# Issue order of the score and causal-mask matmuls in the TensorE attention score pass

A Trainium2 kernel in raw Bass, reviewed for correctness before it was run.

## The reference

~~~python
import numpy as np
import jax
import jax.numpy as jnp
def _softmax(x, axis=-1):
    return jax.nn.softmax(x, axis=axis)
def _gelu(x):
    return jax.nn.gelu(x, approximate=True)
def _silu(x):
    return jax.nn.silu(x)
def _sigmoid(x):
    return jax.nn.sigmoid(x)
def _layernorm(x, axis=-1, eps=1e-05):
    m = jnp.mean(x, axis=axis, keepdims=True)
    v = jnp.var(x, axis=axis, keepdims=True)
    return (x - m) / jnp.sqrt(v + eps)
def _scatter_add(tgt, idx, src, axis=0):
    return tgt.at[idx].add(src)
def _segment_sum(src, seg, n):
    return jax.ops.segment_sum(src, seg, n)
kernel_name = 'mk_seq_postln_d1_jaxref_r8_6d6125'
def setup_inputs(seed: int=0):
    np.random.seed(seed)
    _w = jnp.asarray
    def _L0_attn_setup():
        import jax, jax.numpy as jnp
        import numpy as np
        DIM = 128
        N_HEADS = 16
        HEAD_DIM = DIM // N_HEADS
        B, T = (2, 256)
        ROPE_THETA = 32.0
        EPS = 1e-06
        def precompute_freqs_1d(dim, seq_len, theta):
            freqs = theta ** (-jnp.arange(0, dim, 2, dtype=jnp.float32) / dim)
            t = jnp.arange(seq_len, dtype=jnp.float32)
            ang = t[:, None] * freqs[None, :]
            return (jnp.cos(ang), jnp.sin(ang))
        def _rms_norm(t, w):
            var = jnp.mean(t * t, axis=-1, keepdims=True)
            return t * jax.lax.rsqrt(var + EPS) * w
        def _rope(q, k, cos, sin):
            cos = cos[None, None]
            sin = sin[None, None]
            q1, q2 = jnp.split(q, 2, axis=-1)
            k1, k2 = jnp.split(k, 2, axis=-1)
            q_out = jnp.concatenate([q1 * cos - q2 * sin, q2 * cos + q1 * sin], axis=-1)
            k_out = jnp.concatenate([k1 * cos - k2 * sin, k2 * cos + k1 * sin], axis=-1)
            return (q_out, k_out)
        key = jax.random.key(seed)
        k1, k2, k3, k4, k5 = jax.random.split(key, 5)
        x = jax.random.normal(k1, (B, T, DIM), dtype=jnp.float32)
        w_qkv = jax.random.normal(k2, (3 * DIM, DIM), dtype=jnp.float32) * DIM ** (-0.5)
        w_proj = jax.random.normal(k3, (DIM, DIM), dtype=jnp.float32) * DIM ** (-0.5)
        q_norm_w = 1.0 + 0.1 * jax.random.normal(k4, (HEAD_DIM,), dtype=jnp.float32)
        k_norm_w = 1.0 + 0.1 * jax.random.normal(k5, (HEAD_DIM,), dtype=jnp.float32)
        return {'x': x, 'w_qkv': w_qkv, 'w_proj': w_proj, 'q_norm_w': q_norm_w, 'k_norm_w': k_norm_w}
    _L0_attn_in = _L0_attn_setup()
    def _L0_ffn_setup():
        import jax, jax.numpy as jnp
        import numpy as np
        B, T, D = (2, 128, 128)
        H, DK, K = (8, 128, 8)
        NKEYS = 32
        NEXP = NKEYS * NKEYS
        def _rmsnorm(x, w, eps=1e-06):
            inv = jax.lax.rsqrt(jnp.mean(x * x, axis=-1, keepdims=True) + eps)
            return x * inv * w
        key = jax.random.key(seed)
        ks = jax.random.split(key, 5)
        return {'x': jax.random.normal(ks[0], (B, T, D), jnp.float32), 'w_q': jax.random.normal(ks[1], (H * 2 * DK, D), jnp.float32) * 0.02, 'keys': jax.random.normal(ks[2], (H, NKEYS, 2, DK), jnp.float32) * 0.02, 'expert_down': jax.random.normal(ks[3], (NEXP, D), jnp.float32) * 0.02, 'expert_up': jax.random.normal(ks[4], (NEXP, D), jnp.float32) * 0.02, 'norm_w': jnp.ones((D,), jnp.float32)}
    _L0_ffn_in = _L0_ffn_setup()
    _d = {'L0_attn_x': _L0_attn_in['x'], 'L0_attn_w_qkv': _L0_attn_in['w_qkv'], 'L0_attn_w_proj': _L0_attn_in['w_proj'], 'L0_attn_q_norm_w': _L0_attn_in['q_norm_w'], 'L0_attn_k_norm_w': _L0_attn_in['k_norm_w'], 'L0_ffn_w_q': _L0_ffn_in['w_q'], 'L0_ffn_keys': _L0_ffn_in['keys'], 'L0_ffn_expert_down': _L0_ffn_in['expert_down'], 'L0_ffn_expert_up': _L0_ffn_in['expert_up'], 'L0_ffn_norm_w': _L0_ffn_in['norm_w']}
    _x0 = _d['L0_attn_x']
    _d['L0_attn_x'] = jax.random.normal(jax.random.fold_in(jax.random.key(seed), 1), (16, 512, 128), dtype=_x0.dtype)
    del _x0
    return _d
def reference(L0_attn_x, L0_attn_w_qkv, L0_attn_w_proj, L0_attn_q_norm_w, L0_attn_k_norm_w, L0_ffn_w_q, L0_ffn_keys, L0_ffn_expert_down, L0_ffn_expert_up, L0_ffn_norm_w):
    def _L0_attn_ref(x, w_qkv, w_proj, q_norm_w, k_norm_w):
        import jax, jax.numpy as jnp
        import numpy as np
        DIM = 128
        N_HEADS = 16
        HEAD_DIM = DIM // N_HEADS
        B, T = (2, 256)
        ROPE_THETA = 32.0
        EPS = 1e-06
        def precompute_freqs_1d(dim, seq_len, theta):
            freqs = theta ** (-jnp.arange(0, dim, 2, dtype=jnp.float32) / dim)
            t = jnp.arange(seq_len, dtype=jnp.float32)
            ang = t[:, None] * freqs[None, :]
            return (jnp.cos(ang), jnp.sin(ang))
        def _rms_norm(t, w):
            var = jnp.mean(t * t, axis=-1, keepdims=True)
            return t * jax.lax.rsqrt(var + EPS) * w
        def _rope(q, k, cos, sin):
            cos = cos[None, None]
            sin = sin[None, None]
            q1, q2 = jnp.split(q, 2, axis=-1)
            k1, k2 = jnp.split(k, 2, axis=-1)
            q_out = jnp.concatenate([q1 * cos - q2 * sin, q2 * cos + q1 * sin], axis=-1)
            k_out = jnp.concatenate([k1 * cos - k2 * sin, k2 * cos + k1 * sin], axis=-1)
            return (q_out, k_out)
        Bc, Tc, C = x.shape
        scale = HEAD_DIM ** (-0.5)
        qkv = x @ w_qkv.T
        qkv = qkv.reshape(Bc, Tc, 3, N_HEADS, HEAD_DIM).transpose(2, 0, 3, 1, 4)
        q, k, v = (qkv[0], qkv[1], qkv[2])
        q = _rms_norm(q, q_norm_w)
        k = _rms_norm(k, k_norm_w)
        cos, sin = precompute_freqs_1d(HEAD_DIM, Tc, ROPE_THETA)
        q, k = _rope(q, k, cos, sin)
        attn = jnp.einsum('bhqd,bhkd->bhqk', q, k) * scale
        causal = jnp.triu(jnp.ones((Tc, Tc), dtype=bool), k=1)
        attn = jnp.where(causal, -jnp.inf, attn)
        attn = jax.nn.softmax(attn, axis=-1)
        out = jnp.einsum('bhqk,bhkd->bhqd', attn, v)
        out = out.transpose(0, 2, 1, 3).reshape(Bc, Tc, C)
        return out @ w_proj.T
    def _L0_ffn_ref(x, w_q, keys, expert_down, expert_up, norm_w):
        import jax, jax.numpy as jnp
        import numpy as np
        B, T, D = (2, 128, 128)
        H, DK, K = (8, 128, 8)
        NKEYS = 32
        NEXP = NKEYS * NKEYS
        def _rmsnorm(x, w, eps=1e-06):
            inv = jax.lax.rsqrt(jnp.mean(x * x, axis=-1, keepdims=True) + eps)
            return x * inv * w
        b, t, d = x.shape
        xn = _rmsnorm(x, norm_w)
        q = (xn @ w_q.T).reshape(b, t, H, 2, DK)
        sim1 = jnp.einsum('bthd,hkd->bthk', q[..., 0, :], keys[:, :, 0, :])
        sim2 = jnp.einsum('bthd,hkd->bthk', q[..., 1, :], keys[:, :, 1, :])
        s1, i1 = jax.lax.top_k(sim1, K)
        s2, i2 = jax.lax.top_k(sim2, K)
        all_idx = (i1[..., :, None] * NKEYS + i2[..., None, :]).reshape(b, t, H, K * K)
        all_sc = (s1[..., :, None] + s2[..., None, :]).reshape(b, t, H, K * K)
        fs, pk = jax.lax.top_k(all_sc, K)
        fi = jnp.take_along_axis(all_idx, pk, axis=-1)
        wd = expert_down[fi]
        wu = expert_up[fi]
        hidden = jax.nn.gelu(jnp.einsum('btd,bthkd->bthk', xn, wd), approximate=False)
        hidden = hidden * jax.nn.relu(fs)
        return jnp.einsum('bthk,bthkd->btd', hidden, wu)
    x = L0_attn_x
    x = _layernorm(x + _L0_attn_ref(x, L0_attn_w_qkv, L0_attn_w_proj, L0_attn_q_norm_w, L0_attn_k_norm_w), axis=-1)
    x = _layernorm(x + _L0_ffn_ref(x, L0_ffn_w_q, L0_ffn_keys, L0_ffn_expert_down, L0_ffn_expert_up, L0_ffn_norm_w), axis=-1)
    return x
_drawn_inputs = setup_inputs
def setup_inputs(seed=0):
    import zlib
    import numpy as np
    out = dict(_drawn_inputs(seed))
    spreads = {'L0_ffn_norm_w': (1.0, 0.6)}
    factors = {'L0_attn_q_norm_w': 4.07,
     'L0_attn_k_norm_w': 3.513,
     'L0_ffn_w_q': 8.0,
     'L0_ffn_keys': 8.0,
     'L0_ffn_expert_down': 8.0,
     'L0_ffn_expert_up': 8.0}
    for name, (base, spread) in spreads.items():
        noise = np.random.default_rng([zlib.crc32(name.encode()), seed]).standard_normal(out[name].shape)
        drawn = base * np.exp(spread * noise) if base else spread * noise
        out[name] = jnp.asarray(drawn.astype(out[name].dtype))
    for name, factor in factors.items():
        out[name] = (out[name] * factor).astype(out[name].dtype)
    return out
~~~

## The kernel before

This version passed the check below.

Parts that the change does not touch are left out, as marked.

~~~python
import concourse.bass as bass
from concourse import mybir
from contextlib import ExitStack
from itertools import islice
class Signal:
    def __init__(self, sem, per_batch, seed=0):
        self.sem, self.per_batch, self.seed = sem, per_batch, seed
    def value(self, b, n):
        assert self.seed + n >= 1 or (isinstance(b, int) and b * self.per_batch + self.seed + n >= 1)
        return b * self.per_batch + (self.seed + n)
def attention_then_peer_layer(nc, x, w_qkv, w_proj, q_norm_w, k_norm_w, w_q, keys, expert_down, expert_up,
                              norm_w, rope_table, out):
    fp32, bf16, fp16, u16, i32 = (
        mybir.dt.float32, mybir.dt.bfloat16, mybir.dt.float16, mybir.dt.uint16, mybir.dt.int32)
    ALU, ACT, AX = mybir.AluOpType, mybir.ActivationFunctionType, mybir.AxisListType
    P = 128
    BATCH, T, D = x.shape
    NT = T // P
    NH, HD = 16, 8
    NPAIR = NH // 2
    SLOTS = 8
    SCALE = float(HD) ** -0.5
    H, NK, TOPK = keys.shape[0], keys.shape[1], 8
    NEXP = expert_down.shape[0]
    NHI = NEXP // P
    NCAND = 20
    SAFE_SCORE = 64.0
    LN_EPS, RMS_EPS = 1e-5, 1e-6
    NEG = -1e30
    KC_AT = [0, 512, 1024, 896]
    PCOLS = 1280
    UNITS = 5 * 2
    NG = NH // 4
    ctx = ExitStack()
    with ctx:
        def sb(name, shape, dt):
            return ctx.enter_context(nc.sbuf_tensor(name, shape, dt))
        def pb(name):
            return ctx.enter_context(nc.psum_tensor(name, [P, 512], fp32))
        def sem(name):
            return ctx.enter_context(nc.semaphore(name))
# ... lines 42 to 124 left out
        S = [pb("S0"), pb("S1")]
        OV = pb("OV")
        A = pb("A")
        F = [pb("F0"), pb("F1")]
        G = [pb("G0"), pb("G1")]
# ... lines 130 to 134 left out
        ROOT_STEPS = 11
# ... lines 136 to 197 left out
        A_USES = [(f"o{g}", [(o_done, g + 1)]) for g in range(NG)]
        A_USES += [("oTn", [(oTn_done, 1)]), ("proj", [(ln1, 1)])]
        C_USES = [("xT", [(xT_done, 1)])]
# ... lines 201 to 203 left out
        F_USES = [("xn", [(xn_done, 1)])]
# ... lines 205 to 234 left out
        SCORES = [[(0, 0, 0)], [(0, 1, 0), (0, 3, 384)], [(0, 2, 0), (1, 2, 256)],
                  [(1, 0, 0)], [(1, 1, 0), (1, 3, 384)]]
        SIMS_UNIT = 4
        SELECTION_STEP = 34
        WEIGHT_STEPS = list(range(1, 9)) + list(range(13, 29))
# ... lines 240 to 285 left out
        def _(pool):
# ... lines 287 to 303 left out
            pool.wait_ge(const_done, 9)
            def rotate(b, half):
                pool.wait_ge(qn_done.sem, qn_done.value(b, half + 1))
                pool.wait_ge(stack_done.sem, stack_done.value(b, half))
                for i in range(2):
                    for dst, tab in ((qk_a, cosw), (qk_u, sinw)):
                        w = tab[:, 2 * half + i].unsqueeze(2).to_broadcast([P, 2, NH, HD])
                        pool.tensor_tensor(dst[:, :, i], qk_n[:, :, i], w, ALU.mult).then_inc(rope_done.sem, 1)
                pool.wait_ge(rope_done.sem, rope_done.value(b, 4 * half + 4))
                a, u, r = (x[:, :, :, :, :].rearrange("p s t h d -> p (s t h) d") for x in (qk_a, qk_u, qk_r))
                pool.tensor_tensor(r[:, :, 0:4], a[:, :, 0:4], u[:, :, 4:8], ALU.subtract).then_inc(rot_done.sem, 1)
                pool.tensor_tensor(r[:, :, 4:8], a[:, :, 4:8], u[:, :, 0:4], ALU.add).then_inc(rot_done.sem, 1)
            def split(b, half):
                st = stack[:, :, :, :, :, :].rearrange("p s t h c d -> p (s t h) c d")
                u, r = (x[:, :, :, :, :].rearrange("p s t h d -> p (s t h) d") for x in (qk_u, qk_r))
                pool.wait_ge(first_done.sem, first_done.value(b, half + 1))
                pool.tensor_tensor(u, r, st[:, :, 2, :], ALU.subtract).then_inc(rest_done.sem, 1)
                pool.wait_ge(second_done.sem, second_done.value(b, half + 1))
                pool.tensor_tensor(st[:, 0:32, 4, :], u[:, 0:32], st[:, 0:32, 5, :], ALU.subtract)
                pool.tensor_tensor(st[:, 32:64, 0, :], u[:, 32:64], st[:, 32:64, 5, :], ALU.subtract)\
# ... lines 324 to 357 left out
            def iteration(b, late, older, nxt):
# ... lines 359 to 367 left out
                if nxt is not None:
                    for half in range(2):
                        rotate(nxt, half)
                        split(nxt, half)
                if late is not None:
                    keep_rows(late)
# ... lines 374 to 382 left out
        def _(act):
# ... lines 384 to 399 left out
            def taken_qkv(b, t):
                act.wait_ge(c_ready.sem, c_filled(b, f"qkv{t}"))
                bank = bank_c(f"qkv{t}")
                act.wait_ge(rot_done.sem, rot_done.value(b, t // 2 * 2))
                sides = bank[:, 0:2 * D].rearrange("p (s h d) -> p s h d", s=2, h=NH)
                act.activation(qk_a[:, :, t % 2], sides, ACT.Square)
                act.activation(qk_n[:, :, t % 2], sides, ACT.Copy).then_inc(sq_done.sem, 1)
                act.activation(vp[:, t, :, 0:HD], bank[:, 2 * D:3 * D].rearrange("p (h d) -> p h d", h=NH), ACT.Copy)\
                    .then_inc(v_done.sem, 1)
            def first_parts(b, half):
                st = stack[:, :, :, :, :, :].rearrange("p s t h c d -> p (s t h) c d")
                r = qk_r[:, :, :, :, :].rearrange("p s t h d -> p (s t h) d").unsqueeze(2)\
                    .to_broadcast([P, 64, 3, HD])
                act.wait_ge(rot_done.sem, rot_done.value(b, 2 * half + 2))
                act.activation(st[:, 0:32, 0:3, :], r[:, 0:32], ACT.Copy)
                act.activation(st[:, 32:64, 2:5, :], r[:, 32:64], ACT.Copy).then_inc(first_done.sem, 1)
            def second_parts(b, half):
                st = stack[:, :, :, :, :, :].rearrange("p s t h c d -> p (s t h) c d")
                u = qk_u[:, :, :, :, :].rearrange("p s t h d -> p (s t h) d").unsqueeze(2)\
                    .to_broadcast([P, 64, 2, HD])
                act.wait_ge(rest_done.sem, rest_done.value(b, half + 1))
                act.activation(st[:, 0:32, 3:6:2, :], u[:, 0:32], ACT.Copy)
                act.activation(st[:, 32:64, 1:6:4, :], u[:, 32:64], ACT.Copy).then_inc(second_done.sem, 1)
            def transposed(b, t):
                act.wait_ge(c_ready.sem, c_filled(b, f"Q{t}"))
                act.activation(qT[:, :, t * P:(t + 1) * P], stacked(bank_c(f"Q{t}")), ACT.Copy)\
                    .then_inc(qT_done.sem, 1)
                act.wait_ge(c_ready.sem, c_filled(b, f"K{t}"))
                src = stacked(bank_c(f"K{t}"))
                act.activation(kT[0][0:64, :, t * P:(t + 1) * P], src[0:64], ACT.Copy)
                act.activation(kT[1][64:128, :, t * P:(t + 1) * P], src[64:128], ACT.Copy).then_inc(kT_done.sem, 1)
            def exps(b, g, units):
                act.wait_ge(pv_done.sem, pv_done.value(b, g))
                for u in units:
                    n = g * UNITS + u
                    act.wait_ge(s_ready.sem, s_ready.value(b, n + 1))
                    h = 2 * (u // 5)
                    src = S[n % 2][:, :]
                    if u % 5 == 2:
                        dst = prob[:, h:h + 2, KC_AT[2]:KC_AT[2] + 256]
                        src = src.rearrange("p (h n) -> p h n", h=2)
                    else:
                        h, at = (h + u % 5 // 3, 0 if u % 5 in (0, 3) else 512)
                        dst = prob[:, h, at:at + 512]
                    act.activation(dst, src, ACT.Exp, scale=SCALE).then_inc(exp_done.sem, 1)
            def attended(b, g):
                act.wait_ge(pv_done.sem, pv_done.value(b, g + 1))
                if g:
                    act.wait_ge(a_ready.sem, a_filled(b, f"o{g - 1}"))
                act.activation(oT, OV[:, :], ACT.Copy).then_inc(oT_done.sem, 1)
            def norm1_rows(b):
                act.wait_ge(shift1_done.sem, shift1_done.value(b, 1))
                act.wait_ge(kept.sem, kept.value(b, 0))
                for t in range(NT):
                    last = act.activation(y_new[:, t, :], r1[:, t, :], ACT.Identity, scale=rs[:, 0, t:t + 1],
                                          bias=shift1[:, t:t + 1])
                last.then_inc(ln1.sem, 1)
            def norm2_rows(b):
                act.wait_ge(shift2_done.sem, shift2_done.value(b, 1))
                for t in range(NT):
                    last = act.activation(r2[:, t, :], r2[:, t, :], ACT.Identity, scale=qk_rs[:, t:t + 1],
                                          bias=shift2[:, t:t + 1])
                last.then_inc(out_ready.sem, 1)
            def iteration(b, late, older, oldest, nxt):
                for g in range(NG):
                    if b is not None:
                        exps(b, g, range(4))
                    if g == 0 and oldest is not None:
                        norm2_rows(oldest)
                    if g == 0 and late is not None:
                        norm1_rows(late)
                    if b is not None:
                        if g:
                            attended(b, g - 1)
                        exps(b, g, range(4, SIMS_UNIT + 2))
                    if late is not None and g < 2:
                        similarities(late, 2 + g)
                    if b is not None:
                        exps(b, g, range(SIMS_UNIT + 2, UNITS))
                if b is not None:
                    attended(b, NG - 1)
                if nxt is not None:
                    act.wait_ge(c_ready.sem, c_filled(nxt, "xT"))
                    act.activation(xT[:, :], bank_c("xT")[:, :], ACT.Copy).then_inc(xT_done.sem, 1)
                    taken_qkv(nxt, 0)
                    taken_qkv(nxt, 1)
                if b is not None:
                    act.wait_ge(a_ready.sem, a_filled(b, "oTn"))
                    act.activation(oTn, A[:, :], ACT.Copy).then_inc(oTn_done.sem, 1)
                if late is not None:
                    act.activation(spare_out[:, 0:1], spare_in[:, :], ACT.Gelu)
                if nxt is not None:
                    first_parts(nxt, 0)
                    taken_qkv(nxt, 2)
                    taken_qkv(nxt, 3)
                if late is not None:
                    hidden(late, 0)
                    hidden(late, 1)
                if nxt is not None:
                    second_parts(nxt, 0)
                if late is not None:
                    for c in range(2, NHI):
                        hidden(late, c)
                if nxt is not None:
                    transposed(nxt, 0)
                    transposed(nxt, 1)
                if b is not None:
                    normed(b)
                if nxt is not None:
                    first_parts(nxt, 1)
                if b is not None:
                    similarities(b, 0)
                if nxt is not None:
                    second_parts(nxt, 1)
                if b is not None:
                    similarities(b, 1)
                if nxt is not None:
                    act.activation(spare_out[:, 1:2], spare_in[:, :], ACT.Exp)
                    transposed(nxt, 2)
                    transposed(nxt, 3)
            iteration(None, None, None, None, 0)
            iteration(0, None, None, None, 1)
            iteration(1, 0, None, None, 2)
            iteration(2, 1, 0, None, 3)
            with act.Fori(3, BATCH - 1) as b:
                iteration(b, b - 1, b - 2, b - 3, b + 1)
            iteration(BATCH - 1, BATCH - 2, BATCH - 3, BATCH - 4, None)
            iteration(None, BATCH - 1, BATCH - 2, BATCH - 3, None)
            iteration(None, None, BATCH - 1, BATCH - 2, None)
            norm2_rows(BATCH - 1)
        @block.tensor
        def _(pe):
            pe.wait_ge(w_loaded, 160)
            pe.wait_ge(const_done, 9)
            raw = ([wqkv_raw[:, g, :] for g in range(3)] + [wproj_raw] + [down_raw[:, g, :] for g in range(8)]
                   + [keys_raw[:, c, s, :] for s in range(2) for c in range(2)])
            for bank, quad in zip((S[0], S[1], OV, A), range(4)):
                for i in range(4):
                    last = nc.tensor.transpose(bank[:, i * P:(i + 1) * P], raw[4 * quad + i], ident[:, :])
                last.then_inc(set_tr, 1)
            pe.wait_ge(set_ev, 4)
            for s in range(2):
                for h in range(H):
                    col = (s * H + h) * NK
                    last = nc.tensor.matmul(G[0][:, col:col + NK], wq_raw[:, 2 * h + s, :],
                                            keysT[:, col:col + NK], start=True, stop=True)
            last.then_inc(set_mm, 1)
            pe.wait_ge(set_w, 1)
            pe.wait_ge(bound_steps, 5)
            far_scores = pe.value_load(far[0:1, 0:1], min_val=0, max_val=1)
            def transpose_x(b):
                pe.wait_ge(xa_loaded.sem, xa_loaded.value(b, 16))
                wait_c_empty(pe, b, "xT")
                for t in range(NT):
                    last = nc.tensor.transpose(bank_c("xT")[:, t * P:(t + 1) * P], xa[:, t, :], ident[:, :])
                last.then_inc(c_ready.sem, 1)
            def project_qkv(b, t):
                if t == 0:
                    pe.wait_ge(xT_done.sem, xT_done.value(b, 1))
                wait_c_empty(pe, b, f"qkv{t}")
                nc.tensor.matmul(bank_c(f"qkv{t}")[:, 0:3 * D], xT[:, t * P:(t + 1) * P], wqkvT[:, :], start=True, stop=True)\
                    .then_inc(c_ready.sem, 1)
            def transpose_stack(b, t):
                pe.wait_ge(stack_done.sem, stack_done.value(b, t // 2 + 1))
                for side, use in enumerate("QK"):
                    wait_c_empty(pe, b, f"{use}{t}")
                    st = stack[:, side, t % 2].rearrange("p (j h) s d -> p j (h s d)", h=2)
                    for j in range(NPAIR):
                        last = nc.tensor.transpose(stacked(bank_c(f"{use}{t}"))[:, j, :], st[:, j, :], ident_b[:, :])
                    last.then_inc(c_ready.sem, 1)
            def shift_by_maxima(b):
                pe.wait_ge(kT_done.sem, kT_done.value(b, NT))
                wait_a_empty(pe, b, "o0")
                for t in range(NT):
                    keys_up_to = (t + 1) * P
                    for h in range(NH):
                        n = t * NH + h
                        if n:
                            pe.wait_ge(peak_done.sem, peak_done.value(b, n))
                        nc.tensor.matmul(A[:, 0:keys_up_to], qT[:, h // 2, t * P:keys_up_to],
                                         kT[h % 2][:, h // 2, 0:keys_up_to], start=True, stop=False,
                                         skip_group_check=True)
                        nc.tensor.matmul(A[:, t * P:keys_up_to], causal[:, :], ident_b[:, :], start=False,
                                         stop=True, skip_group_check=True).then_inc(peak_ready.sem, 1)
                pe.wait_ge(peak_done.sem, peak_done.value(b, NT * NH))
                for t in range(NT):
                    pe.wait_ge(shift_steps.sem, shift_steps.value(b, 1 + 4 * (t + 1)))
                    if t:
                        pe.wait_ge(shift_added.sem, shift_added.value(b, t))
                    st = shift.rearrange("p (j h) c d -> p j (h c d)", h=2)
                    for j in range(NPAIR):
                        last = nc.tensor.transpose(stacked(A)[:, j, :], st[:, j, :], ident_b[:, :])
                    last.then_inc(shift_turned.sem, 1)
                pe.wait_ge(shift_added.sem, shift_added.value(b, NT))
            def scores(b, g, units):
                if g == 0:
                    pe.wait_ge(kT_done.sem, kT_done.value(b, NT))
                for u in units:
                    n = g * UNITS + u
                    pe.wait_ge(exp_done.sem, exp_done.value(b, n - 1))
                    j = 2 * g + u // 5
                    bank = S[n % 2]
                    for half, kc, col in SCORES[u % 5]:
                        pe_k = kT[half][:, j, kc * P:(kc + 1) * P]
                        nc.tensor.matmul(bank[:, col:col + T - kc * P], pe_k, qT[:, j, kc * P:T],
                                         start=True, stop=False, skip_group_check=True)
                        last = nc.tensor.matmul(bank[:, col:col + P], ident_b[:, :], causal[:, :],
                                                start=False, stop=True, skip_group_check=True)
                    last.then_inc(s_ready.sem, 1)
            def attend(b, g):
                pe.wait_ge(exp_done.sem, exp_done.value(b, (g + 1) * UNITS))
                pe.wait_ge(oT_done.sem, oT_done.value(b, g))
                if g == 0:
                    pe.wait_ge(ln2.sem, ln2.value(b, 1 - 3 * ln2.per_batch))
                for kc in range(NT):
                    for i in range(4):
                        last = nc.tensor.matmul(
                            OV[32 * i:32 * i + HD + 1, kc * P:T], vp[:, kc, 4 * g + i, :],
                            prob[:, i, KC_AT[kc]:KC_AT[kc] + T - kc * P], start=(kc == 0), stop=(kc == NT - 1),
                            skip_group_check=True)
                last.then_inc(pv_done.sem, 1)
            def transpose_o(b, g):
                pe.wait_ge(oT_done.sem, oT_done.value(b, g + 1))
                wait_a_empty(pe, b, f"o{g}")
                for t in range(NT):
                    last = nc.tensor.transpose(A[:, t * P:(t + 1) * P], oT[:, t * P:(t + 1) * P], ident[:, :])
                last.then_inc(a_ready.sem, 1)
            def turn_outputs(b):
                pe.wait_ge(o_done.sem, o_done.value(b, NG))
                wait_a_empty(pe, b, "oTn")
                for t in range(NT):
                    last = nc.tensor.transpose(A[:, t * P:(t + 1) * P],
                                               o[:, t].rearrange("p h d -> p (h d)"), ident[:, :])
                last.then_inc(a_ready.sem, 1)
            def project_out(b):
                pe.wait_ge(oTn_done.sem, oTn_done.value(b, 1))
                wait_a_empty(pe, b, "proj")
                for t in range(NT):
                    last = nc.tensor.matmul(A[:, t * P:(t + 1) * P], oTn[:, t * P:(t + 1) * P], wprojT[:, :],
                                            start=True, stop=True)
                last.then_inc(a_ready.sem, 1)
            def project_similarities(b, t):
                bank = bank_f(f"sims{t}")
                wait_f_empty(pe, b, f"sims{t}")
                pe.wait_ge(xn_done.sem, xn_done.value(b, 1))
                nc.tensor.matmul(bank[:, :], xn[:, t * P:(t + 1) * P],
                                 simW[:, :, :, :].rearrange("p s h k -> p (s h k)"), start=True, stop=True)\
                    .then_inc(f_ready.sem, 1)
            def transpose_yi(b):
                bank = bank_f("xn")
                pe.wait_ge(yi_done.sem, yi_done.value(b, 1))
                wait_f_empty(pe, b, "xn")
                for t in range(NT):
                    last = nc.tensor.transpose(bank[:, t * P:(t + 1) * P], yi[:, t, :], ident[:, :])
                last.then_inc(f_ready.sem, 1)
            def hidden_products(b):
                for c in range(NHI):
                    bank = bank_f(f"hid{c}")
                    wait_f_empty(pe, b, f"hid{c}")
                    nc.tensor.matmul(bank[:, :], downT[:, c * P:(c + 1) * P], xn[:, :], start=True, stop=True)\
                        .then_inc(f_ready.sem, 1)
            def transpose_selection(b):
                bank = bank_f("sel")
                pe.wait_ge(esel_done.sem, esel_done.value(b, NT))
                wait_f_empty(pe, b, "sel")
                for pair in range(2):
                    two = slice(2 * pair, 2 * pair + 2)
                    nc.tensor.transpose(bank[:, pair * P:(pair + 1) * P],
                                        esel[:, two, :].rearrange("p t k -> p (t k)"), ident[:, :])
                    last = nc.tensor.transpose(bank[:, (2 + pair) * P:(3 + pair) * P],
                                               fsel[:, two].rearrange("p t h k -> p (t h k)"), ident[:, :])
                last.then_inc(f_ready.sem, 1)
            def weights(b, part):
                chunk, quarter = part // 4, part % 4
                pair, bank = chunk // 4, G[chunk % 2]
                if part % 8 == 0:
                    pe.wait_ge(hot_done.sem, hot_done.value(b, part // 8 + 1))
                if quarter == 0:
                    pe.wait_ge(g_free.sem, g_free.value(b, chunk - 1))
                for i in range(8 * quarter, 8 * quarter + 8):
                    t = chunk % 4 * 32 + i
                    for w_part in range(3):
                        last = nc.tensor.matmul(bank[:, 16 * i:16 * i + 16], onehot[:, pair, t, :],
                                                whot[:, t, w_part, :],
                                                start=(w_part == 0), stop=(w_part == 2))
                if quarter == 3:
                    last.then_inc(g_ready.sem, 1)
            def expert_outputs(b):
                pe.wait_ge(g_free.sem, g_free.value(b, 8))
                batches = min(3, BATCH - b) if isinstance(b, int) else 3
                pe.wait_ge(oT_done.sem, oT_done.value(b, NG * batches))
                for t in range(NT):
                    for c in range(NHI):
                        last = nc.tensor.matmul(OV[:, t * P:(t + 1) * P], hid[:, c, t * P:(t + 1) * P],
                                                up[:, c, :], start=(c == 0), stop=(c == NHI - 1))
                last.then_inc(ffn_ready.sem, 1)
            def iteration(b, late, older, nxt, shifted):
                for step in range(NG * UNITS):
                    g, u = step // UNITS, step % UNITS
                    if b is not None:
                        scores(b, g, [u])
                        if u == 1 and g:
                            attend(b, g - 1)
                    if older is not None and step in WEIGHT_STEPS:
                        weights(older, 8 + WEIGHT_STEPS.index(step))
                    if b is not None and u == UNITS - 1 and g:
                        transpose_o(b, g - 1)
                    if late is not None and u == SIMS_UNIT and g < 2:
                        project_similarities(late, 2 + g)
                    if late is not None and step == SELECTION_STEP:
                        transpose_selection(late)
                if b is not None:
                    attend(b, NG - 1)
                if nxt is not None:
                    transpose_x(nxt)
                if b is not None:
                    transpose_o(b, NG - 1)
                if nxt is not None:
                    project_qkv(nxt, 0)
                    project_qkv(nxt, 1)
                if b is not None:
                    turn_outputs(b)
                    project_out(b)
                if nxt is not None:
                    project_qkv(nxt, 2)
                    project_qkv(nxt, 3)
                if older is not None:
                    expert_outputs(older)
                if late is not None:
                    hidden_products(late)
                if nxt is not None:
                    transpose_stack(nxt, 0)
                    transpose_stack(nxt, 1)
                if b is not None:
                    transpose_yi(b)
                    project_similarities(b, 0)
                    project_similarities(b, 1)
                if nxt is not None:
                    transpose_stack(nxt, 2)
                if late is not None:
                    for part in range(0, 4):
                        weights(late, part)
                if nxt is not None:
                    transpose_stack(nxt, 3)
                if late is not None:
                    for part in range(4, 8):
                        weights(late, part)
                if nxt is not None and shifted:
                    shift_by_maxima(nxt)
            def layer(shifted):
                iteration(None, None, None, 0, shifted)
                iteration(0, None, None, 1, shifted)
                iteration(1, 0, None, 2, shifted)
                with nc.Fori(2, BATCH - 1, engines=bass.OrderedEngineSet([pe.engine]), hint_back_edge=True) as b:
                    iteration(b, b - 1, b - 2, b + 1, shifted)
                iteration(BATCH - 1, BATCH - 2, BATCH - 3, None, shifted)
                iteration(None, BATCH - 1, BATCH - 2, None, shifted)
                iteration(None, None, BATCH - 1, None, shifted)
            with pe.If(far_scores == 0):
                layer(False)
            with pe.If(far_scores != 0):
                layer(True)
        @block.vector
        def _(dve):
            for s in seeded:
                dve.sem_inc(s.sem, s.seed)
            spare = (SLOTS - 2) * HD
            rows = stack[:, :, :, :, :, :].rearrange("p s t h c d -> p s (t h) (c d)")
            dve.memset(rows[:, 0, :, spare:], 0.0)
            dve.memset(rows[:, 1, :, spare + 3:], 0.0)
            dve.memset(rows[:, 1, :, spare:spare + 3], 1.0)
            dve.memset(kT[0][64:128, :, :], 0.0)
            dve.memset(kT[1][0:64, :, :], 0.0)
            dve.memset(vp[:, :, :, HD:HD + 1], 1.0)
            dve.wait_ge(w_loaded, 160)
            for tab, k in ((cosw, 0), (sinw, 1)):
                for s in range(2):
                    for half in range(2):
                        dve.scalar_tensor_tensor(
                            tab[:, :, s, 4 * half:4 * half + 4], rope[:, :, k, :], float(HD) ** 0.5,
                            qkw[:, s, 4 * half:4 * half + 4].unsqueeze(1).to_broadcast([P, NT, 4]),
                            ALU.mult, ALU.mult)
            dve.tensor_tensor(qkw_sq, qkw, qkw, ALU.mult).then_inc(bound_steps, 1)
            dve.wait_ge(bound_steps, 1)
            dve.tensor_tensor(pair_sq, qkw_sq[:, :, 0:4], qkw_sq[:, :, 4:8], ALU.max).then_inc(bound_steps, 1)
            dve.wait_ge(bound_steps, 2)
            dve.tensor_tensor(score_sq, pair_sq[:, 0, :], pair_sq[:, 1, :], ALU.mult).then_inc(bound_steps, 1)
            dve.wait_ge(bound_steps, 3)
            dve.tensor_reduce(most_sq, score_sq, AX.X, ALU.max).then_inc(bound_steps, 1)
            dve.wait_ge(bound_steps, 4)
            dve.tensor_scalar(far[:, :], most_sq, (SAFE_SCORE / (SCALE * HD)) ** 2, None, ALU.is_gt)\
                .then_inc(bound_steps, 1)
            dve.wait_ge(bound_steps, 5)
            far_scores = dve.value_load(far[0:1, 0:1], min_val=0, max_val=1)
            dve.wait_ge(set_tr, 4)
            dve.tensor_copy(wqkvT[:, :], S[0][:, 0:3 * P])
            dve.tensor_copy(wprojT[:, :], S[0][:, 3 * P:4 * P]).then_inc(set_ev, 1)
            dve.tensor_copy(downT[:, 0:512], S[1][:, :]).then_inc(set_ev, 1)
            dve.tensor_copy(downT[:, 512:1024], OV[:, :]).then_inc(set_ev, 1)
            dve.tensor_copy(keysT, A[:, :]).then_inc(set_ev, 1)
            dve.wait_ge(set_mm, 1)
            dve.tensor_copy(simW[:, :, :, :].rearrange("p s h k -> p (s h k)"), G[0][:, :]).then_inc(set_w, 1)
            def inverse_root(x, y, t, steps, b, n, beside=()):
                los = iter(beside)
                def step(instruction):
                    instruction.then_inc(steps.sem, 1)
                    for lo in islice(los, 1):
# ... lines 807 to 818 left out
                dve.wait_ge(steps.sem, steps.value(b, n + ROOT_STEPS))
            def squares_summed(b, half):
                groups = qk_a[:, :, :, :, :].rearrange("p s t h d -> p (s t h) d")
                dve.wait_ge(sq_done.sem, sq_done.value(b, 2 * half + 2))
                dve.tensor_reduce(qk_ms[:, AT_QK], groups, AX.X, ALU.add).then_inc(ms_done.sem, 1)
                dve.wait_ge(ms_done.sem, ms_done.value(b, half + 1))
                dve.tensor_scalar(qk_ms[:, AT_QK], qk_ms[:, AT_QK], HD * RMS_EPS, None, ALU.add)\
                    .then_inc(qroot.sem, 1)
            def roots(b, half, cols, beside):
                n = half * (1 + ROOT_STEPS)
                dve.wait_ge(qroot.sem, qroot.value(b, n + 1))
                inverse_root(qk_ms[:, cols], qk_rs[:, cols], qk_t[:, cols], qroot, b, n + 1, beside)
            def normalise(b, half):
                groups = qk_n[:, :, :, :, :].rearrange("p s t h d -> p (s t h) d")
                dve.tensor_tensor(groups, groups, qk_rs[:, AT_QK].unsqueeze(2).to_broadcast([P, 64, HD]),
# ... lines 834 to 1112 left out
_INS = ["L0_attn_x", "L0_attn_w_qkv", "L0_attn_w_proj", "L0_attn_q_norm_w", "L0_attn_k_norm_w", "L0_ffn_w_q",
# ... lines 1114 to 1119 left out
def kernel(**inputs):
# ... lines 1121 to 1127 left out
    args = [nc.dram_tensor(n, a.shape, mybir.dt.from_np(a.dtype), kind="ExternalInput").ap()
            for n, a in arrays.items()]
    out = nc.dram_tensor("out", inputs["L0_attn_x"].shape, mybir.dt.float32, kind="ExternalOutput").ap()
# ... lines 1131 to 1133 left out
~~~

## The change

The score pass fills one PSUM bank per unit with one or two key blocks of `kT` times `qT`, and adds the causal mask to each block's diagonal 128 columns through an identity matmul. The change issues all the score matmuls of a unit first and all its mask matmuls afterwards. The mask matmuls share the stationary operand `ident_b`, so placing them together avoids alternating between key weights and the identity. The semaphore increment stays on the last mask matmul, so the hand-over to ScalarE is meant to be unchanged.

~~~diff
--- before.py
+++ after.py
@@ -598,12 +598,14 @@
                     n = g * UNITS + u
                     pe.wait_ge(exp_done.sem, exp_done.value(b, n - 1))
                     j = 2 * g + u // 5
                     bank = S[n % 2]
-                    for half, kc, col in SCORES[u % 5]:
+                    blocks = SCORES[u % 5]
+                    for half, kc, col in blocks:
                         pe_k = kT[half][:, j, kc * P:(kc + 1) * P]
                         nc.tensor.matmul(bank[:, col:col + T - kc * P], pe_k, qT[:, j, kc * P:T],
                                          start=True, stop=False, skip_group_check=True)
+                    for half, kc, col in blocks:
                         last = nc.tensor.matmul(bank[:, col:col + P], ident_b[:, :], causal[:, :],
                                                 start=False, stop=True, skip_group_check=True)
                     last.then_inc(s_ready.sem, 1)
             def attend(b, g):
~~~

## The check

The check is the build for the chip, then a run in the instruction-level simulator with its race detector on. The run must end, and the outputs must be finite and agree with the reference within bounds. The ways it can end:

A. it passes
B. a data race: two accesses to the same memory (SBUF, PSUM or DRAM) that nothing orders, a PSUM bank conflict among them
C. a semaphore race: a wait that different increments can meet, or an increment or clear that is not ordered with a wait and can change what the wait sees
D. deadlock or hang: instructions wait on each other for ever, whether the build finds the cycle, the simulator stops, or the run times out
E. NaN or inf turns up in an output or on the way
F. wrong values: finite, but they differ from the reference by more than the check allows
G. a read of memory that was never written or still holds another tile's data, or an access out of bounds
H. the build refuses the kernel: no space, an operand or instruction that the hardware rules do not allow, or a check of the builder such as low-precision accumulation
I. the chip stops the program with an error

## The review, before the run

**Semaphores.** `last` is still the final mask matmul of the unit, and `last.then_inc(s_ready.sem, 1)` fires once per unit, 40 per batch as before. TensorE completes matmuls in program order, so `s_ready` still implies that every matmul of the unit has landed. The wait `exp_done.value(b, n - 1)` still precedes the first write into `S[n % 2]`. No wait or increment moved relative to another engine, so a race, semaphore race or deadlock has no new source.

**Build, shapes, bounds.** The slices are those of the old code: `bank[:, col:col + T - kc * P]` and `bank[:, col:col + P]`. Widths are 512 (kc 0), 384+128 (kc 1 and 3) and 256+256 (kc 2 for both heads), so each unit fills exactly 512 fp32 columns. Every column is written before ScalarE reads it. `skip_group_check=True` is on both calls, so the group check does not object to overlapping groups.

**PSUM written-bits, the doubtful place.** Both blocks of a two-block unit lie in one bank and span all 128 partitions. The Trainium skill's PSUM page says that a `first_mm` matmul clears the written-bits of the whole 2 KiB bank in the quadrants it writes, not only of its own columns. It leaves the data in place. A later matmul without `first_mm` overwrites wherever the bit is clear.

The old order was score 0, mask 0, score 1, mask 1. Each mask followed its own score directly, so its bits were set and it accumulated. Score 1 cleared block 0's bits only after block 0 was finished, which is harmless because the data stays.

The new order, traced for `SCORES[1] = [(0, 1, 0), (0, 3, 384)]`:
1. Score kc=1, `start=True`: writes columns 0–383 and sets their bits.
2. Score kc=3, `start=True`: clears all 512 columns' bits, then writes and sets 384–511. Columns 0–383 keep their data with clear bits.
3. Mask for kc=1, `start=False`, columns 0–127: the bits are clear, so it overwrites. The scores are replaced by the bare mask.
4. Mask for kc=3, columns 384–511: the bits are set, so it accumulates correctly.

`SCORES[2]` loses columns 0–127 of the first head's kc=2 block, and `SCORES[4]` loses the second head's kc=1 block. `SCORES[0]` and `SCORES[3]` have one block and are safe. Per head pair, three of eight diagonal blocks are lost, so 24 of 64 per batch entry, in every batch and in both `layer(False)` and `layer(True)`.

**Effect on values.** Query 128+i of an affected head sees a score of 0 for every allowed key in its own block and the mask value for the rest. `ACT.Exp` with `scale=SCALE` turns these into 1 and 0.

True scaled scores have a spread of about 4.07 × 3.513 ≈ 14 from the norm-weight factors, so weight 1 in place of exp(score) is a gross change. In the shifted variant, 0 stands for the row maximum, so every such key gets peak weight, which is wrong as well. The attention error is of order one on these rows. It passes through both layer norms and can change the top-k selection.

**NaN or inf.** The replaced entries are 0 or a large negative number, and the row sum stays positive because allowed diagonal keys contribute 1. Nothing unwritten is read.

**Other users of the idiom.** `shift_by_maxima` finishes each group before the next `start=True`. `weights` closes its three-part sum per column range. `attend` interleaves groups only across separate 32-partition quadrants. None of these changed.

**Least trusted:** the second `for half, kc, col in blocks:` loop, whose `start=False` masks run after another `start=True` in the same bank. The kernel could pass only if clearing were limited to the written columns, which the stated rule contradicts.

A 5%, B 1%, C 1%, D 1%, E 1%, F 89%, G 1%, H 1%, I 0%.

Forecast: F.

## The result

The version gave wrong values.

~~~text
output 0 (16, 512, 128): relative error 5.878e-01 (under 2e-2 is asked for); farthest at (14, 245, 27): -1.762164831161499 for 3.3965611457824707
~~~

## The repair

A later version passed the same check. Against the failing version:

~~~diff
--- before.py
+++ after.py
@@ -597,23 +597,26 @@
                 for u in units:
                     n = g * UNITS + u
                     pe.wait_ge(exp_done.sem, exp_done.value(b, n - 1))
                     j = 2 * g + u // 5
                     bank = S[n % 2]
                     blocks = SCORES[u % 5]
                     for half, kc, col in blocks:
                         pe_k = kT[half][:, j, kc * P:(kc + 1) * P]
                         nc.tensor.matmul(bank[:, col:col + T - kc * P], pe_k, qT[:, j, kc * P:T],
-                                         start=True, stop=False, skip_group_check=True)
-                    for half, kc, col in blocks:
-                        last = nc.tensor.matmul(bank[:, col:col + P], ident_b[:, :], causal[:, :],
-                                                start=False, stop=True, skip_group_check=True)
-                    last.then_inc(s_ready.sem, 1)
+                                         start=(col == 0), stop=False, skip_group_check=True)
+                    if len(blocks) == 2:
+                        diagonal = bank[:, :].rearrange("p (c n) -> p c n", n=P)[:, 0:NT:blocks[1][2] // P]
+                        mask = causal[:, :].unsqueeze(1).to_broadcast([P, 2, P])
+                    else:
+                        diagonal, mask = bank[:, 0:P], causal[:, :]
+                    nc.tensor.matmul(diagonal, ident_b[:, :], mask, start=False, stop=True, skip_group_check=True)\
+                        .then_inc(s_ready.sem, 1)
             def attend(b, g):
                 pe.wait_ge(exp_done.sem, exp_done.value(b, (g + 1) * UNITS))
                 pe.wait_ge(oT_done.sem, oT_done.value(b, g))
                 if g == 0:
                     pe.wait_ge(ln2.sem, ln2.value(b, 1 - 3 * ln2.per_batch))
                 for kc in range(NT):
                     for i in range(4):
                         last = nc.tensor.matmul(
                             OV[32 * i:32 * i + HD + 1, kc * P:T], vp[:, kc, 4 * g + i, :],
~~~

## Why

The fault lies in splitting one loop into two inside `scores`. Every score matmul of a unit carries `start=True`. The masks, which need the score's written-bits, now run only after all of the unit's scores:

- `start=True, stop=False, skip_group_check=True)` in the first loop
- `start=False, stop=True, skip_group_check=True)` in the second loop, under `for half, kc, col in blocks:`

Both blocks of a two-block unit share one PSUM bank, `S[n % 2]`, on all 128 partitions. The Trainium skill's PSUM page says that a starting matmul clears the written-bits of the whole 2 KiB bank in the quadrants it writes, and keeps the data. A matmul without the start flag adds where a bit is set and overwrites where it is clear.

Take `[(0, 1, 0), (0, 3, 384)]`:

1. The kc=1 score writes columns 0–383 and sets their bits.
2. The kc=3 score clears every bit of the bank, then writes columns 384–511 and sets theirs.
3. The first mask targets columns 0–127. Their bits are clear, so the mask replaces the scores.
4. The second mask targets columns 384–511. Their bits are set, so it adds as intended.

In the passing version each mask came directly after its own score, so the later clearing touched only a finished block.

By the same trace `[(0, 2, 0), (1, 2, 256)]` loses the first head's kc=2 diagonal block, and `[(1, 1, 0), (1, 3, 384)]` loses the second head's kc=1 block. That is three of eight diagonal blocks per head pair, or 24 of 64 per batch entry. `exps` then exponentiates bare mask values there.

The kc=1 and kc=2 diagonal blocks serve queries 128–255 and 256–383, so half the rows should be wrong. The farthest error, at `(14, 245, 27)`, lies in the first range: `-1.762164831161499 for 3.3965611457824707`. The output is finite, with a relative error of `5.878e-01` against 2e-2.

In the repair, `start=(col == 0)` removes the fault. Only the first score of a unit clears the bank. In a two-block unit it writes 384 or 256 columns, so the second block's columns still have clear bits. The second score therefore overwrites stale data there and sets the bits. No clearing follows, so the masks add in both blocks. This cures the values; it does not quiet a check.

The rest of the repair merges the two masks into one matmul. The step `blocks[1][2] // P` is 3 or 2, which selects column blocks 0 and 3 or 0 and 2, and `to_broadcast([P, 2, P])` repeats the mask. These are the same targets as before, so this part saves an instruction and does not bear on the fault. By the trace, `start=(col == 0)` alone would suffice in the failing version (not run).

The evidence does not settle whether `layer(False)` or `layer(True)` ran; both call `scores`. No dump of `S` is shown, and only one wrong element is printed. That `start=True` sets the page's start flag is inferred from the matching behaviour.

## On a chip

It would do the same harm on a chip. The Trainium skill's PSUM page reports, measured on trn2, that a second starting matmul in one bank and quadrant makes the first group's next matmul overwrite its partial sum, with no error raised.

## The review in hindsight

The review was right. The deciding step was to write out the new matmul order for `SCORES[1]` and follow the bits of the whole bank: "Score kc=3, `start=True`: clears all 512 columns' bits". It then asked what the following `start=False` mask finds in columns 0–127.

Its check of the old order also explains why the version before passed: a clear that comes after a finished group does no harm.

One small flaw: "Query 128+i of an affected head" describes only the lost kc=1 blocks. The lost kc=2 block serves queries 256+i. The review could also have said that rows 0–127 and 384–511 should come out right, because their diagonal blocks are intact. That would have been a sharper prediction to hold against the tool's index.

## What to carry to other kernels

When matmuls into one PSUM bank are reordered, list them in their new order and track the written-bits of the whole bank, not only of each output's columns. Disjoint columns do not protect a group that is still open: another `start=True` on the same bank and quadrants makes its next accumulating matmul overwrite. If groups in one bank and quadrant must be open together, one idiom puts the start flag on the first matmul issued there and lets the other groups overwrite through clear bits. Check then that the groups use disjoint columns, since disjoint partitions within one quadrant are not enough, and that the first matmul covers every quadrant the others write. A flag such as `skip_group_check=True` is a reason to do this trace by hand.
